# A change to a kernel

A Trainium2 kernel in raw Bass. Each change is traced through the code before it is run; then its result is given, and at the end why.

## The inputs

From the reference program:

~~~python
kernel_name = 'mk_gps_d1_gnn_r8_c8af1e'
~~~

The reference program's inputs, by name, type and shape:

~~~text
x: float32 [8192, 512]
src: int32 [131072]
dst: int32 [131072]
edge_weight: float32 [131072]
L0_gnn_weight: float32 [512, 512]
L0_mix_Wqkv: float32 [512, 1536]
L0_mix_bqkv: float32 [1536]
L0_mix_Pmat: float32 [64, 256]
L0_mix_Wproj: float32 [512, 512]
L0_mix_bproj: float32 [512]
L0_mix_W1: float32 [512, 1024]
L0_mix_b1: float32 [1024]
L0_mix_W2: float32 [1024, 512]
L0_mix_b2: float32 [512]
L0_mix_g1: float32 [512]
L0_mix_be1: float32 [512]
L0_mix_g2: float32 [512]
L0_mix_be2: float32 [512]
L0_ffn_W1: float32 [512, 512]
L0_ffn_b1: float32 [512]
L0_ffn_W2: float32 [512, 512]
L0_ffn_b2: float32 [512]
~~~

## The kernel

This version passes the check below. Parts that the changes do not touch are left out, as marked.

~~~python
import concourse.bass as bass
from concourse import mybir
from contextlib import ExitStack
F32 = mybir.dt.float32
F16 = mybir.dt.float16
I32 = mybir.dt.int32
ALU = mybir.AluOpType
ACT = mybir.ActivationFunctionType
X = mybir.AxisListType.X
P = 128
N, D, E = 8192, 512, 131072
KB = D // P
HEADS, DH, NF = 8, 64, 256
PAIRS = HEADS // 2
HID = 1024
JB = HID // P
EPS = 1e-5
KSUM_EPS = 1e-6
NT = 4
CT = NT * P
CHUNKS = N // CT
VW = DH + 1
WS = 256.0
FS = 2.0 ** 15
PARTS = ((0, 0), (0, 1), (1, 0))
MS = NT * PAIRS
# ... lines 27 to 41 left out
TILES = SUPERS * SUP
GROUPS = SEG * SUP // GT
GSUP = GT // SUP
MMB = 4
# ... lines 46 to 72 left out
B_STEPS = MS + 5
# ... lines 74 to 108 left out
def build(nc, x, src, dst, ew, wgT, wqkv, bqkv, pmat, wproj, bproj, w1, b1, w2, b2, g1, be1, g2, be2,
          f1T, fb1, f2T, fb2, bqkv_c, out):
    xn_d = nc.dram_tensor("xn_d", (N, D), F32).ap()
    h_d = nc.dram_tensor("h_d", (N, 2 * D), F16).ap()
    y_d = nc.dram_tensor("y_d", (N, D), F32).ap()
    agg_d = nc.dram_tensor("agg_d", (BLOCKS * P, D), F32).ap()
# ... lines 115 to 118 left out
    x_v, xn_v, y_v, out_v, agg_v, h_v = rows(x), rows(xn_d), rows(y_d), rows(out), rows(agg_d), rows(h_d)
    qT_v = qT_d.rearrange("p (c k) -> p c k", c=CHUNKS)
    with ExitStack() as ctx:
        def sb(name, shape, dt=F32):
            return ctx.enter_context(nc.sbuf_tensor(name, shape, dt))
        def sem(name):
            return ctx.enter_context(nc.semaphore(name))
        def layer(area, size):
            at = [0]
            def lay(*shape, dt=F32):
                n = 1
                for s in shape:
                    n *= s
                words = n if dt != F16 else n // 2
                a = area[:, at[0]:at[0] + words]
                at[0] += words
                assert at[0] <= size, at[0]
                if dt != F32:
                    a = a.bitcast(dt)
                names = "abcde"[:len(shape)]
                if len(shape) > 1:
                    a = a.rearrange(f"p ({' '.join(names)}) -> p {' '.join(names)}", **dict(zip(names, shape)))
                return a
# ... lines 142 to 148 left out
        pbd = sb("pbd", [P, 2, 2 * NF], F16)
# ... lines 150 to 155 left out
        wproj_s = sb("wproj_s", [P, 2, KB, D], F16)
# ... lines 157 to 175 left out
        at, lay = layer(slots[:, :, :].rearrange("p t f -> p (t f)"), 3 * (TILES + 4))
# ... lines 177 to 181 left out
        runs = lay(2, HALF); firstT = lay(HALF, dt=I32); hi_i = lay(HALF, dt=I32)
        ARENA = 29952
        arena = sb("arena", [P, ARENA])
        at, lay = layer(arena, ARENA)
        wqkv_s = lay(2, KB, 3 * D, dt=F16); wg_s = lay(2, KB, D, dt=F16)
        WEIGHTS_END = at[0]
        xz = lay(NT, D); xn = lay(NT, D)
        hT = lay(2, KB, CT, dt=F16); qT = lay(2, 4, CT, dt=F16); kT = lay(2, 4, CT, dt=F16)
        v = lay(2, NT, HEADS, VW, dt=F16)
        kp = lay(2, 2, NT, 2 * NF, dt=F16)
        tmp = lay(MMB, CT)
        hb = lay(2 * NT, D, dt=F16).rearrange("p (t h) n -> p t h n", h=2)
        picked = lay(SORT_COLS, BLOCKS)
        first = lay(2 * SORT_COLS * BLOCKS, dt=F16)
        at[0] = WEIGHTS_END
        raw = lay(JB * D + KB * HID + KB * D)
        bv_raw = lay(D); bv_h = lay(D, dt=F16)
        srci = lay(COLS, dt=I32); ewf = lay(COLS); lanei = lay(COLS, dt=I32)
        ohb = lay(OHB, COLS, dt=F16)
        count = lay(HALF); firstf = lay(HALF)
        lo_i = lay(HALF, dt=I32); hl = lay(2, HALF, dt=F16)
        samehalf = lay(P); otherhalf = lay(P); upto = lay(P)
        sup_i = lay(SUPERS, dt=I32); sup_f = lay(SUPERS); passed = lay(SUPERS, dt=F16)
        blk_f = lay(SUPERS)
        lane_i = lay(P, dt=I32); blkid_i = lay(BLOCKS, dt=I32); blkid_f = lay(BLOCKS); row_f = lay(2)
        tot = lay(2); toti = lay(2, dt=I32); supn = lay(2); ends = lay(2)
        at[0] = 0
        qTb = lay(2, 4, CT, dt=F16); xnb = lay(NT, D)
        qp = lay(2, 2 * NF); qpT = lay(2, 4, P)
        att = lay(2, D); attT = lay(2, 2, KB, P, dt=F16)
        x1 = lay(NT, D); z2 = lay(NT, D)
        h2T = lay(2, KB, CT, dt=F16); gT = lay(2, JB, CT, dt=F16); tmp_b = lay(MMB, CT)
        oh = lay(2 * SUP, 2, P, dt=F16)
# ... lines 215 to 221 stand in the diff
        f1_s = wproj_s
        f2_s = w1_s[:, :, :, :].rearrange("p h k n -> p (h k n)")[:, 0:2 * KB * D]\
            .rearrange("p (h k n) -> p h k n", h=2, k=KB)
        ps = ctx.enter_context(nc.psum_tensor("ps", [P, 8, 512], F32))
        mm_bank = lambda u: ps[:, u % MMB, :]
# ... lines 227 to 233 stand in the diff
            slots_loaded idle qb_loaded xnb_loaded xb_made qpT_made att_full att_made x1_made z2_made y_made y_stored y3_stored
# ... lines 235 to 241 stand in the diff
         slots_loaded, idle, qb_loaded, xnb_loaded, xb_made, qpT_made, att_full, att_made, x1_made, z2_made, y_made,
# ... lines 243 to 249 stand in the diff
        OUT_CREDIT = NT
        LOADS_W = 4 + 8
        def hold(eng, s, value):
            eng.wait_ge(s, value)
            eng.sem_inc(idle, 1)
# ... lines 255 to 303 left out
        def _(sp):
            cols = lambda a: a.rearrange("(p c) -> p c", p=P)
            wide = lambda w: w.rearrange("(k p) n -> p k n", p=P)
            def raw_at(start, k, n):
                return raw[:, start:start + k * n].rearrange("p (k n) -> p k n", n=n)
            sp.sem_inc(acc_saved, SAVED_CREDIT)
            sp.dma_start(srci, cols(src)).then_inc(loaded_edges, 16)
            sp.dma_start(raw_at(0, KB, 3 * D), wide(wqkv)).then_inc(loaded_w, 16)
            sp.wait_ge(slots_cleared, 1)
            sp.dma_start(slots_d.rearrange("(p t) f -> p t f", p=P), slots[:, 0:TILES, :]).then_inc(zeroed, 16)
            sp.dma_start(ewf, cols(ew)).then_inc(recs_loaded, 16)
            sp.dma_start(dsti, cols(dst)).then_inc(recs_loaded, 16)
            sp.dma_start(raw_at(KB * 3 * D, KB, D), wide(wgT)).then_inc(loaded_w, 16)
            p0 = KB * 4 * D
            sp.wait_ge(consts_made, PBD_CLEARED)
            sp.dma_start(raw[0:DH, p0:p0 + NF], pmat).then_inc(loaded_w, 16)
            sp.dma_start(raw[DH:P, p0 + NF:p0 + 2 * NF], pmat).then_inc(loaded_w, 16)
            for to, of in ((bq, bqkv_c[:, 0:4]), (bk, bqkv_c[:, 4:8]), (g1c, g1), (be1c, be1), (g2c, g2), (be2c, be2),
                           (b1c, b1), (fb1c, fb1)):
                sp.dma_start(to[:, :], of).then_inc(loaded_w, 16)
            sp.dma_start(bv_raw[0:2, :], bqkv[2 * D:3 * D].partition_broadcast(2)).then_inc(loaded_w2, 16)
# ... lines 325 to 331 stand in the diff
            sp.wait_ge(first_split, 1)
            for part in range(2):
                for h in range(2):
# ... lines 335 to 339 left out
            sp.dma_start(xz, x_v[:, 0, :, :]).then_inc(x_loaded, 16)
# ... lines 341 to 349 left out
            sp.dma_start(xz, x_v[:, 1, :, :]).then_inc(x_loaded, 16)
            def a_chunk(i, load=True, last=False):
# ... lines 352 to 356 left out
                if load:
                    sp.wait_ge(tr_full, (i + 1) * TR_A + KB)
                    sp.dma_start(xz, x_v[:, i + 2, :, :]).then_inc(x_loaded, 16)
# ... lines 360 to 372 left out
            sp.dma_start(qTb.rearrange("p h k n -> p (h k n)"), qT_v[:, 0, :]).then_inc(qb_loaded, 16)
            sp.dma_start(xnb, xn_v[:, 0, :, :]).then_inc(xnb_loaded, 16)
            def load_q(i):
                sp.wait_ge(exp_made, (i + 1) * MS + CHUNKS * MS)
                sp.dma_start(qTb.rearrange("p h k n -> p (h k n)"), qT_v[:, (i + 1) % CHUNKS, :]).then_inc(qb_loaded, 16)
            def load_xn(i):
                sp.wait_ge(x1_made, i * NT + NT)
                sp.dma_start(xnb, xn_v[:, (i + 1) % CHUNKS, :, :]).then_inc(xnb_loaded, 16)
            def store_y(i):
                sp.wait_ge(y_made, i * NT + (NT - 1))
                sp.dma_start(y_v[:, i, 0:NT - 1, :], x1[:, 0:NT - 1, :]).then_inc(y_stored, 16)
            def store_y3(i):
                sp.wait_ge(y_made, i * NT + NT)
                sp.dma_start(y_v[:, i, NT - 1, :], y3).then_inc(y3_stored, 16)
# ... lines 387 to 403 left out
            F1, F2, F3 = (sum(seg_plan(True)[0:n]) // AR * AR for n in (NT, MS, B_STEPS))
            with sp.Fori(B1, CHUNKS) as i:
                flush(i, 0, F1)
                store_y(i - 1)
                flush(i, F1, F2)
                load_q(i)
                flush(i, F2, F3)
# ... lines 411 to 437 stand in the diff
                c_load(b + 2, b)
            with sp.Fori(0, CHUNKS // 2 - 2) as r:
                for b in range(2):
# ... lines 441 to 444 left out
                    c_load(i + 4, b)
# ... lines 446 to 449 left out
        def _(pool):
            g = nc.gpsimd
            made = [0]
            def const(ins):
                ins.then_inc(consts_made, 1)
                made[0] += 1
            const(g.memset(raw[:, KB * 4 * D:KB * 4 * D + 2 * NF], 0.0))
# ... lines 457 to 470 left out
            pool.wait_ge(consts_made, made[0])
            const(g.memset(pick[:, P:P + 1], 1.0))
            assert made[0] == EARLY_CONSTS
            def diag(m, base):
                const(g.affine_select(out=m, in_=m, compare_op=ALU.not_equal, fill=1.0, base=base,
# ... lines 476 to 479 left out
            for q in range(4):
                pool.wait_ge(consts_made, made[0])
                const(g.memset(hilo[32 * q:32 * q + 1, :], float(P)))
            pool.wait_ge(consts_made, made[0])
            const(g.affine_select(out=below[:, :], in_=below[:, :], compare_op=ALU.is_gt, fill=0.0, base=0,
                                  pattern=[[1, P]], channel_multiplier=-1))
            halves = upto[0:BLOCKS, :].rearrange("p (a b) -> p a b", a=2)
            const(g.affine_select(out=halves, in_=halves, compare_op=ALU.is_ge, fill=0.0, base=0,
                                  pattern=[[0, 2], [1, BLOCKS]], channel_multiplier=-1))
            pool.wait_ge(consts_made, made[0])
            diag(samehalf, BLOCKS)
            pool.wait_ge(consts_made, made[0])
            diag(samehalf, -BLOCKS)
            assert made[0] == ALL_CONSTS
            pool.wait_ge(recs_loaded, 32)
            g.tensor_copy(rec16[:, :, 2], ewf).then_inc(recs_made, 1)
            g.tensor_copy(rec[:, :, 2].bitcast(I32), dsti).then_inc(recs_made, 1)
            hold(pool, recs_made, 2)
# ... lines 498 to 503 stand in the diff
                g.tensor_copy(stage_rec[:, :, :], rec[:, bass.ds(i * CCOLS, CCOLS), :]).then_inc(staged, 1)
                g.tensor_copy(stage_addr[:, :], addr[:, bass.ds(i * CCOLS, CCOLS)]).then_inc(staged, 1)
# ... lines 506 to 527 left out
            pool.wait_ge(ffn_loaded, 32)
            for m in (f1_raw, f2_raw):
                for k in range(KB):
# ... lines 531 to 542 stand in the diff
                    hold(pool, out_free, i - 1)
# ... lines 544 to 550 stand in the diff
                for b in range(2):
                    i = 2 * r + b
                    add_x(i + 1, 1 - b, r + b)
                    add_bias(i, b)
            add_x(CHUNKS - 1, 1, CHUNKS // 2 - 1)
# ... lines 556 to 558 left out
        def _(act):
            a = nc.scalar
            def weights(to, of, s, scale=WS):
                a.activation(to, of, ACT.Copy, scale=scale).then_inc(s, 1)
# ... lines 563 to 576 stand in the diff
                a.activation(high, of, func, **kw).then_inc(hi_made, 1)
            def z_high(i, k):
                act.wait_ge(tr_full, i * TR_A + (k + 1))
                both(tmp[:, k, :], hT[:, 0, k, :], ps[:, TR0 + k % 2, :], ACT.Identity, bias=be1c[:, k:k + 1],
                     scale=g1c[:, k:k + 1])
            def x_high(i, k):
                act.wait_ge(tr_full, i * TR_A + (KB + k + 1))
                a.activation(xT[:, 0, k, :], ps[:, TR0 + k % 2, :], ACT.Copy).then_inc(hi_made, 1)
            def make_z(i):
                hold(act, z_ready, i + 1)
                for t in range(NT):
                    a.activation(xz[:, t, :], xn[:, t, :], ACT.Identity, bias=shift[:, t:t + 1],
                                 scale=rstd[:, t:t + 1]).then_inc(z_made, 1)
# ... lines 590 to 594 left out
            def a_chunk(i, last=False):
# ... lines 596 to 609 left out
                for part, to, bias in (("q", qT, bq), ("k", kT, bk)):
                    for j in range(4):
                        s = slot((part, j))
                        act.wait_ge(mm_full, mm_a(i, (part, j)))
                        both(s, to[:, 0, j, :], mm_bank(MM_A[part, j]), ACT.Identity, bias=bias[:, j:j + 1],
                             scale=1.0 / WS)
                if not last:
                    make_z(i + 1)
                for t in range(NT):
                    act.wait_ge(mm_full, mm_a(i, ("v", t)))
                    a.activation(v[:, 0, t, :, 0:DH], mm_bank(MM_A["v", t]).rearrange("p (h e) -> p h e", e=DH),
                                 ACT.Copy, scale=1.0 / WS).then_inc(hi_made, 1)
                if not last:
                    for k in range(KB):
                        act.wait_ge(tr_full, (i + 1) * TR_A + (k + 1))
                        s = slot(("z", k))
                        both(s, hT[:, 0, k, :], ps[:, TR0 + k % 2, :], ACT.Identity, bias=be1c[:, k:k + 1],
                             scale=g1c[:, k:k + 1])
# ... lines 628 to 631 left out
                for h in range(PAIRS):
# ... lines 633 to 646 left out
                    a.activation(hb[:, h, 0, :], mm_bank(MM_A["g", h]), ACT.Copy, scale=1.0 / WS).then_inc(hi_made, 1)
# ... lines 648 to 657 left out
            def b_chunk(i):
                first = isinstance(i, int) and i == 0
                for n in range(B_STEPS):
# ... lines 661 to 667 left out
                    if 1 <= n <= MS:
# ... lines 669 to 672 left out
                        a.activation(qpT[:, m % 2, :, :], ps[:, TR0, :], ACT.Copy).then_inc(qpT_made, 1)
                    if ("att", (n - 6) // 4) in TR_B and (n - 6) % 4 == 0:
# ... lines 675 to 678 left out
                        a.activation(attT[:, t % 2, 0, :, :], ps[:, TR0, :], ACT.Copy).then_inc(hi_made, 1)
# ... lines 680 to 703 left out
            def c_chunk(i, b):
                first = isinstance(i, int) and i == 0
                for k in range(KB):
                    act.wait_ge(tr_full, i * KB + (TR_C0 + k + 1))
                    a.activation(z3T[:, 0, k, :], ps[:, Z3_BANKS[k], :], ACT.Copy).then_inc(hi_made, 1)
                for j in range(KB):
                    if not first:
                        hold(act, lo_made, c_val(i - 1, ("f", j)))
                    act.wait_ge(mm_full, mm_f1(i, j))
                    both(tmp_c[:, j, :], fT[:, b, 0, j, :], mm_bank(j), ACT.Gelu, bias=fb1c[:, j:j + 1],
                         scale=1.0 / WS)
# ... lines 715 to 720 left out
        def _(dve):
            vec = nc.vector
            ch = Chain()
            def link(ins):
                ch.step(ins)
                hold(dve, dve_done, ch.value())
# ... lines 727 to 734 left out
            link(vec.memset(slots[:, :, :], 0.0))
            dve.sem_inc(slots_cleared, 1)
# ... lines 737 to 739 left out
            dve.wait_ge(consts_made, EARLY_CONSTS)
# ... lines 741 to 745 left out
            dve.wait_ge(loaded_edges, 16)
            link(vec.tensor_scalar(lanei, srci, P - 1, None, ALU.bitwise_and))
            link(vec.tensor_scalar(srci, srci, 7, None, ALU.logical_shift_right))
            dve.wait_ge(zeroed, 16)
            link(vec.tensor_copy(bucket, srci))
            vec.tensor_copy(rec[:, :, 0], lanei).then_inc(lanes_made, 1)
# ... lines 752 to 759 left out
                        hold(dve, counted, r * OHB + (b + 2 - OHB))
                    one_block(OHB * r + b, b)
            def low(to, of, high, s, scale=WS):
# ... lines 763 to 772 stand in the diff
            link(vec.tensor_copy(count, ps[:, RANK_BANK, :]))
            k, d = 0, 1
            while d < HALF:
                vec.tensor_copy(runs[:, 1 - k, 0:d], runs[:, k, 0:d])
                link(vec.tensor_tensor(runs[:, 1 - k, d:HALF], runs[:, k, d:HALF], runs[:, k, 0:HALF - d], ALU.add))
                k, d = 1 - k, 2 * d
            vec.tensor_tensor(tot[:, 0:1], runs[:, k, HALF - 1:HALF], count[:, HALF - 1:HALF], ALU.add)\
# ... lines 780 to 782 left out
            link(vec.tensor_scalar(toti[:, 0:1], ps[:, 6, 0:1], float(SUP_EDGES - 1), None, ALU.add))
            link(vec.tensor_scalar(toti[:, 1:2], toti[:, 0:1], 8, None, ALU.logical_shift_right))
            vec.tensor_scalar(supn[:, 0:1], toti[:, 1:2], 1.0, None, ALU.max).then_inc(dve_setup, 1)
            dve.wait_ge(pe_setup, 2)
            link(vec.tensor_copy(ends[:, 0:1], ps[:, 4, 0:1]))
            link(vec.tensor_tensor(ends[:, 1:2], ends[:, 0:1], supn[:, 0:1], ALU.subtract))
            link(vec.scalar_tensor_tensor(ends[:, 1:2], ends[:, 1:2], float(SUP_EDGES), tot[:, 1:2],
                                          ALU.mult, ALU.add))
            vec.tensor_scalar(passed[0:BLOCKS, :], sup_f[0:BLOCKS, :], ends[0:BLOCKS, 0:1], None, ALU.is_ge)
            vec.tensor_scalar(firstf, runs[:, k, :], ends[:, 1:2], None, ALU.add).then_inc(dve_setup, 1)
# ... lines 793 to 797 left out
            link(vec.tensor_copy(firstT, ps[:, 0, :]))
# ... lines 799 to 801 left out
            link(vec.tensor_scalar(lo_i, firstT, P - 1, None, ALU.bitwise_and))
            vec.tensor_copy(hl[:, 0, :], hi_i)
            vec.tensor_copy(hl[:, 1, :], lo_i).then_inc(first_split, 1)
            dve.wait_ge(loaded_w2, 64)
            link(vec.tensor_scalar(bv_raw[0:2, :], bv_raw[0:2, :], WS, None, ALU.mult))
            link(vec.tensor_copy(bv_h[0:2, :], bv_raw[0:2, :]))
            link(vec.scalar_tensor_tensor(bv2[:, :], bv_h[0:2, :], row_f[0:2, 0:1], bv_raw[0:2, :],
                                          ALU.mult, ALU.subtract))
            dve.wait_ge(weights_high, 6)
# ... lines 811 to 823 stand in the diff
                if p == 0:
                    ins = vec.tensor_scalar(vpe[:, :], mv[:, :, 1], EPS, None, ALU.add)
                elif p == 1:
                    ins = vec.tensor_scalar(guess[:, :], vpe[:, :].bitcast(I32), 1, None, ALU.logical_shift_right)
                elif p == 2:
                    ins = vec.tensor_scalar(rstd[:, :].bitcast(I32), guess[:, :], -1.0, float(0x5F3759DF),
                                            ALU.mult, ALU.add)
                elif p % 3 == 0:
                    ins = vec.scalar_tensor_tensor(half_vy[:, :], rstd[:, :], -0.5, rstd[:, :], ALU.mult, ALU.mult)
                elif p % 3 == 1:
                    ins = vec.tensor_tensor(half_vy[:, :], half_vy[:, :], vpe[:, :], ALU.mult)
                else:
                    ins = vec.scalar_tensor_tensor(rstd[:, :], half_vy[:, :], 1.5, rstd[:, :], ALU.add, ALU.mult)
                ch.step(ins)
                norm_at["root"] = ch.value()
            def statistics(of):
                for t in range(NT):
                    last = vec.bn_stats(stats[:, t, :], of[:, t, :])
                link(last)
                for t in range(NT):
                    last = vec.bn_aggr(mv[:, t, :], stats[:, t, :])
                link(last)
            def apply(to, of):
                hold(dve, dve_done, norm_at["root"])
                for t in range(NT):
                    last = vec.tensor_scalar(to[:, t, :], of[:, t, :], mv[:, t, 0:1], rstd[:, t:t + 1],
                                             ALU.subtract, ALU.mult)
                return last
            def normalise(to, of):
# ... lines 853 to 878 left out
            def rank(i, r):
                hold(dve, rank_full, i * SORT_STEPS + (r + 1))
                settle()
                vec.tensor_tensor(picked, ps[:, RANK_BANK, :].rearrange("p (c b) -> p c b", b=BLOCKS),
                                  onehot[:, r % 2, :, :], ALU.mult).then_inc(rank_free, 1)
# ... lines 884 to 887 left out
            def z_low(i, k, slot, value):
                hold(dve, hi_made, value)
                vec.tensor_tensor(hT[:, 1, k, :], tmp[:, slot, :], hT[:, 0, k, :], ALU.subtract).then_inc(lo_made, 1)
# ... lines 891 to 901 left out
            def kv_add(i, h):
                hold(dve, kv_full, i * PAIRS + (h + 1))
                to = kv[:, 2 * h:2 * h + 2, :, :].rearrange("p h c e -> p (h c e)")
                vec.scalar_tensor_tensor(to, ps[:, KV_BANK, 0:4 * VW], 1.0 / (FS * float(NF) ** 0.5), to,
                                         ALU.mult, ALU.add).then_inc(kv_free, 1)
            def a_chunk(i, last=False):
                mm, hi, lo, tm = A_LAST if last else A_BODY
                high = lambda key: a_val(1, i, key, last)
# ... lines 910 to 928 left out
                for t in range(NT):
                    hold(dve, hi_made, high(("v", t)))
                    vec.scalar_tensor_tensor(v[:, 1, t, :, 0:DH],
                                             mm_bank(MM_A["v", t]).rearrange("p (h e) -> p h e", e=DH), 1.0 / WS,
                                             v[:, 0, t, :, 0:DH], ALU.mult, ALU.subtract).then_inc(lo_made, 1)
# ... lines 934 to 943 left out
                def g_low(h):
                    hold(dve, hi_made, high(("g", h)))
                    vec.scalar_tensor_tensor(hb[:, h, 1, :], mm_bank(MM_A["g", h]), 1.0 / WS, hb[:, h, 0, :],
                                             ALU.mult, ALU.subtract).then_inc(lo_made, 1)
                for h in range(PAIRS):
# ... lines 949 to 961 left out
                    if h == PAIRS - 1:
# ... lines 963 to 966 left out
                        vec.scalar_tensor_tensor(addr[:, bass.ds(i * CCOLS, CCOLS)], posl, float(TILES), post,
                                                 ALU.mult, ALU.add).then_inc(addr_made, 1)
# ... lines 969 to 992 left out
            def make_oh(s, b):
                for t in range(SUP):
                    c = s * SUP + t
                    w = slots16[:, bass.ds(c, 1), 2:4].rearrange("p a h -> p (a h)")
                    last = vec.scalar_tensor_tensor(
# ... lines 998 to 1000 left out
            def seg_sum(i, k):
# ... lines 1002 to 1005 left out
                vec.scalar_tensor_tensor(acc[:, k % AR, :], acc[:, (k - 1) % AR, :], keep[:, bass.ds(s, 1)],
                                         ps[:, SEG0 + k % 2, :], ALU.mult, ALU.add).then_inc(acc_made, 1)
# ... lines 1008 to 1012 left out
            def norm_part(i, t, p):
# ... lines 1014 to 1027 left out
                elif p == 11:
                    vec.tensor_scalar(z2[:, t, :], x1[:, t, :], mv[:, t, 0:1], y, ALU.subtract, ALU.mult)\
                        .then_inc(z2_made, 1)
                    return
                elif p % 2:
                    ins = vec.scalar_tensor_tensor(vpe[:, c], y, y, half_vy[:, c], ALU.mult, ALU.mult)
                else:
                    ins = vec.scalar_tensor_tensor(y, vpe[:, c], 1.5, y, ALU.add, ALU.mult)
# ... lines 1036 to 1043 left out
            def add_b2(i, a, b):
                hold(dve, z2_made, i * NT + b)
                to = x1[:, a:b, :]
                if b == NT:
                    to = y3.rearrange("p (t n) -> p t n", t=1)
# ... lines 1049 to 1052 left out
            def b_chunk(i, with_seg):
                first = isinstance(i, int) and i == 0
                todo = seg_plan(with_seg)
                done = [0]
                def fill(n):
                    for _ in range(n):
                        seg(i, done[0])
                        done[0] += 1
                for n in range(B_STEPS):
# ... lines 1062 to 1067 left out
                    if 3 <= n < MS + 3:
# ... lines 1069 to 1076 left out
                        vec.tensor_tensor(att[:, t % 2, h * P:(h + 1) * P].rearrange("p (h e) -> p h e", e=DH),
                                          att_out[:, :, 0:DH], rden[:, m, :].unsqueeze(2).broadcast_to([P, 2, DH]),
                                          ALU.mult).then_inc(att_made, 1)
# ... lines 1080 to 1091 left out
                    if n >= 8 and n % 4 == 0:
# ... lines 1093 to 1099 left out
                        vec.scalar_tensor_tensor(x1[:, t, :], bank_b(i, u), 1.0 / WS, xnb[:, t, :],
                                                 ALU.mult, ALU.add).then_inc(x1_made, 1)
# ... lines 1102 to 1126 left out
                    if n >= 6 and (n - 6) % 4 == 0 and (n - 6) // 4 < NT:
                        t = (n - 6) // 4
                        hold(dve, hi_made, b_val(i, ("att", t)))
                        vec.tensor_tensor(attT[:, t % 2, 1, :, :].rearrange("p k n -> p (k n)"), ps[:, TR0, :],
                                          attT[:, t % 2, 0, :, :].rearrange("p k n -> p (k n)"), ALU.subtract)\
                            .then_inc(lo_made, 1)
                for part, to, count_, u0 in (("h", h2T, KB, 0), ("up", gT, JB, KB)):
# ... lines 1134 to 1136 left out
                    for k in range(count_):
                        hold(dve, hi_made, b_val(i, (part, k)))
                        vec.tensor_tensor(to[:, 1, k, :], tmp_b[:, (u0 + k) % MMB, :], to[:, 0, k, :], ALU.subtract)\
                            .then_inc(lo_made, 1)
                        fill(todo[B_STEPS + u0 + k])
# ... lines 1142 to 1146 left out
            link(vec.memset(slots[:, TILES:TILES + 4, :], 0.0))
# ... lines 1148 to 1154 left out
            low(flat(f1_s[:, 1]), flat(f1_raw), flat(f1_s[:, 0]), ffn_low)
            low(flat(f2_s[:, 1]), flat(f2_raw), flat(f2_s[:, 0]), ffn_low)
            for t in range(NT):
                take_down(CHUNKS - 1, t)
            dve.wait_ge(ffn_low, 2)
# ... lines 1160 to 1167 stand in the diff
                statistics(yb[:, b, :, :])
            def put_z3(i, b, first=False):
                if not first:
                    hold(dve, tr_full, i * KB + TR_C0)
                apply(z3, yb[:, b, :, :]).then_inc(z3_made, 1)
                hold(dve, z3_made, i + 1)
            def z3_low(i):
                for k in range(KB):
                    hold(dve, hi_made, c_val(i, ("z", k)))
                    vec.tensor_tensor(z3T[:, 1, k, :], ps[:, Z3_BANKS[k], :], z3T[:, 0, k, :], ALU.subtract)\
                        .then_inc(lo_made, 1)
            def f_low(i, b, j):
                hold(dve, hi_made, c_val(i, ("f", j)))
                vec.tensor_tensor(fT[:, b, 1, j, :], tmp_c[:, j, :], fT[:, b, 0, j, :], ALU.subtract)\
                    .then_inc(lo_made, 1)
            def put_out(i, b, t):
                if t == 0:
                    hold(dve, x2b_made, i + 1)
# ... lines 1186 to 1194 stand in the diff
                        f_low(i + 1, 1 - b, p // 3)
                    if p == ROOT - 3:
                        put_out(i, b, 0)
                put_z3(i + 2, b)
# ... lines 1199 to 1205 stand in the diff
            C_LINKS = 2 + ROOT
            alone(0, 0, first=True)
            z3_low(0)
            alone(1, 1)
            for j in range(KB):
# ... lines 1211 to 1218 stand in the diff
                f_low(CHUNKS - 1, 1, j)
            for i in range(CHUNKS - 2, CHUNKS):
                for t in range(NT):
                    put_out(i, i % 2, t)
        @block.tensor
        def _(pe):
# ... lines 1225 to 1233 left out
            pe.wait_ge(consts_made, EARLY_CONSTS)
# ... lines 1235 to 1245 left out
            pe.wait_ge(consts_made, ALL_CONSTS)
# ... lines 1247 to 1299 left out
            def a_bank(key, i, last):
# ... lines 1301 to 1307 left out
                late = last and u >= MMB
                if name in ("q", "k"):
                    pe.wait_ge(hi_made, a_val(1, j, (name, k), late))
                elif name in ("v", "g"):
                    pe.wait_ge(lo_made, a_val(2, j, (name, k), late))
# ... lines 1313 to 1315 left out
            def a_chunk(i, last=False):
# ... lines 1317 to 1338 left out
                for h in range(PAIRS):
                    for t in range(NT):
                        bank = a_bank(("e", NT * h + t), i, last)
                        mm3(bank, [(both(kT, h, slice(t * P, (t + 1) * P)), both(pbd, al))]).then_inc(mm_full, 1)
# ... lines 1343 to 1381 left out
            def b_chunk(i, with_seg):
                first = isinstance(i, int) and i == 0
                table = MM_B1 if first else MM_B
                todo = seg_plan(with_seg)
                done = [0]
                def fill(n):
                    for _ in range(n):
                        seg(i, done[0])
                        done[0] += 1
                def take(key):
                    u = table[key]
                    if u < MMB:
                        if not first:
                            pe.wait_ge(hi_made, b_val(i - 1, ("up", JB - MMB + u)))
# ... lines 1396 to 1424 left out
                pe.wait_ge(qb_loaded, i * 16 + 16)
                for n in range(B_STEPS):
                    if n < MS:
                        t, h = n // PAIRS, n % PAIRS
                        bank = take(("e", n))
                        mm3(bank, [(both(qTb, h, slice(t * P, (t + 1) * P)), both(pbd, al))]).then_inc(mm_full, 1)
                    if not first and n in DOWN_AT[:-1]:
# ... lines 1432 to 1438 stand in the diff
                        bank = take_tr(("q", m))
# ... lines 1440 to 1446 stand in the diff
                        m = n - 2
                        pe.wait_ge(qpT_made, i * MS + (m + 1))
                        if m >= 1:
                            pe.wait_ge(att_made, i * MS + m)
                        h = m % PAIRS
                        for e in range(2):
                            for c in range(2):
# ... lines 1454 to 1459 stand in the diff
                        bank = take_tr(("att", t))
                        for k in range(KB):
                            ins = tr(bank[:, k * P:(k + 1) * P], att[:, t % 2, k * P:(k + 1) * P], ident[:, :])
                        ins.then_inc(tr_full, 1)
                    if n >= 7 and (n - 7) % 4 == 0 and (n - 7) // 4 < NT:
                        t = (n - 7) // 4
                        pe.wait_ge(lo_made, b_val(i, ("att", t)))
                        mm3(take(("proj", t)),
                            [([attT[:, t % 2, p, k, :] for p in range(2)], both(wproj_s, k, al)) for k in range(KB)])\
                            .then_inc(mm_full, 1)
                pe.wait_ge(z2_made, i * NT + NT)
                for k in range(KB):
                    transposes(take_tr(("h", k)), z2, k)
                    fill(todo[B_STEPS + k])
                pe.wait_ge(lo_made, b_val(i, ("h", KB - 1)))
                for j in range(JB):
                    mm3(take(("up", j)), [(both(w1_s, k, slice(j * P, (j + 1) * P)), both(h2T, k, al))
                                          for k in range(KB)]).then_inc(mm_full, 1)
                    fill(todo[B_STEPS + KB + j])
# ... lines 1479 to 1481 left out
            pe.wait_ge(lo_made, b_val(CHUNKS - 1, ("up", JB - 1)))
# ... lines 1483 to 1546 left out
~~~

## The check

Each version is built for the chip and then run in the instruction-level simulator with its race detector on. The run must end, and the outputs must be finite and agree with the reference within bounds. A version can fail by a data race, a semaphore race, a deadlock, NaN or inf, wrong values, a read of memory that it has not written, or a refusal by the build. The simulator fills memory that was never written with NaN and refuses most reads of bytes that still belong to an earlier tile. The race detector takes semaphore waits and drains, with what follows from them, as order. Queue order serves between TensorE's matmuls and transposes, except in the row-tile case below; on another engine it does not order a compute instruction's write after an earlier compute instruction's read, whatever the distance. It also counts as data races, when nothing orders them, two engines on one PSUM bank and 32-partition quadrant, reads included; two matmuls from different row tiles of one tiling mode into one bank and quadrant; and two Pool instructions in which different Q7 cores both read or both write the same 16 partitions, the cores being counted from each operand's start partition. A wait on an engine's compute instruction covers its earlier compute instructions. Most reads of SBUF or PSUM bytes last written under another tensor's name are refused, padding included.

## Change 1, to the kernel above

~~~diff
--- before.py
+++ after.py
@@ -215,7 +215,7 @@
         acc = lay(AR, D); y3 = lay(D)
         ring = lay(GS, GT, 2 * D, dt=F16)
         at[0] = 0
-        aggb = lay(2, NT, D); yb = lay(2, NT, D); xb = lay(2, NT, D)
+        xb = lay(2, NT, D); yb = lay(2, NT, D); aggb = lay(2, NT, D)
         outb = lay(2, NT, D); z3 = lay(NT, D)
         z3T = lay(2, KB, CT, dt=F16); fT = lay(4, KB, CT, dt=F16); tmp_c = lay(MMB, CT)
         fT = fT.rearrange("p (b h) k n -> p b h k n", b=2)
@@ -227,7 +227,7 @@
         TR0, KV_BANK, RANK_BANK, ATT_BANK, SEG0 = 4, 6, 7, 5, 6
         F2_BANKS, Z3_BANKS = (6, 7, 0, 1), (4, 5, 2, 3)
         att_out = ps[:, ATT_BANK, 0:2 * VW].rearrange("p (h e) -> p h e", e=VW)
-        names = """loaded_edges loaded_w loaded_w2 consts_made zeroed slots_cleared recs_loaded lanes_made recs_made weights_high weights_low
+        names = """loaded_edges loaded_w loaded_w2 consts_made zeroed slots_cleared recs_loaded lanes_made recs_made scaled weights_high weights_low first_low
             counted onehot_made pe_setup dve_setup dve_done first_split first_stored setup_left
             x_loaded xn_made xn_stored z_ready z_made first_loaded q_stored h_stored mm_full tr_full hi_made lo_made
             tmp_made max_made exp_made kv_full kv_free rank_full rank_free addr_made staged scattered phase_done
@@ -235,7 +235,7 @@
             brow_loaded dst_staged oh_made seg_full acc_made acc_saved agg_stored ffn_loaded tril_made ffn_high
             ffn_low x2_made x2b_made yx_made z3_made out_made out_stored out_free""".split()
         S = {n: sem(n) for n in names}
-        (loaded_edges, loaded_w, loaded_w2, consts_made, zeroed, slots_cleared, recs_loaded, lanes_made, recs_made, weights_high, weights_low,
+        (loaded_edges, loaded_w, loaded_w2, consts_made, zeroed, slots_cleared, recs_loaded, lanes_made, recs_made, scaled, weights_high, weights_low, first_low,
          counted, onehot_made, pe_setup, dve_setup, dve_done, first_split, first_stored, setup_left,
          x_loaded, xn_made, xn_stored, z_ready, z_made, first_loaded, q_stored, h_stored, mm_full, tr_full, hi_made, lo_made,
          tmp_made, max_made, exp_made, kv_full, kv_free, rank_full, rank_free, addr_made, staged, scattered, phase_done,
@@ -243,7 +243,8 @@
          y_stored, y3_stored, brow_loaded, dst_staged, oh_made, seg_full, acc_made, acc_saved, agg_stored, ffn_loaded, tril_made,
          ffn_high, ffn_low, x2_made, x2b_made, yx_made, z3_made, out_made, out_stored, out_free) = S.values()
         gathered = [sem(f"gathered{s}") for s in range(GS)]
-        c_loaded = [sem(f"c_loaded{s}") for s in range(2)]
+        yx_loaded = [sem(f"yx_loaded{s}") for s in range(2)]
+        agg_loaded = [sem(f"agg_loaded{s}") for s in range(2)]
         SEG_CREDIT = GS * GSUP
         ACC_CREDIT = 2
         SAVED_CREDIT = AR
@@ -325,7 +326,7 @@
             sp.dma_start(brow[:, 0, :], bproj.partition_broadcast(P)).then_inc(brow_loaded, 16)
             sp.dma_start(brow[:, 1, :], b2.partition_broadcast(P)).then_inc(brow_loaded, 16)
             sp.wait_ge(weights_high, 3)
-            sp.wait_ge(weights_low, 3)
+            sp.wait_ge(first_low, 3)
             sp.dma_start(raw_at(0, KB, HID), wide(w1)).then_inc(loaded_w2, 16)
             sp.dma_start(raw_at(KB * HID, JB, D), wide(w2)).then_inc(loaded_w2, 16)
             sp.dma_start(raw_at(KB * HID + JB * D, KB, D), wide(wproj)).then_inc(loaded_w2, 16)
@@ -411,27 +412,36 @@
                 load_xn(i)
                 store_y3(i - 1)
                 flush(i, F3, SEG)
+            def yx_load(i, b):
+                sp.dma_start(xb[:, b, :, :], x_v[:, i, :, :]).then_inc(yx_loaded[b], 16)
+                sp.dma_start(yb[:, b, :, :], y_v[:, i, :, :]).then_inc(yx_loaded[b], 16)
+            sp.wait_ge(qb_loaded, 16 * (CHUNKS + 1))
+            sp.wait_ge(xnb_loaded, 16 * (CHUNKS + 1))
+            sp.wait_ge(z2_made, CHUNKS * NT)
+            sp.wait_ge(y_stored, 16 * (CHUNKS - 1))
+            sp.wait_ge(y3_stored, 16 * (CHUNKS - 1))
+            for b in range(2):
+                yx_load(b, b)
             store_y(CHUNKS - 1)
             store_y3(CHUNKS - 1)
             sp.wait_ge(y_stored, 16 * CHUNKS)
             sp.wait_ge(y3_stored, 16 * CHUNKS)
             sp.wait_ge(agg_stored, 16 * BLOCKS)
-            sp.wait_ge(qb_loaded, 16 * (CHUNKS + 1))
-            sp.wait_ge(xnb_loaded, 16 * (CHUNKS + 1))
             sp.sem_inc(phase_done, 1)
             sp.wait_ge(phase_done, 9)
             sp.dma_start(brow[:, 0, :], fb2.partition_broadcast(P)).then_inc(brow_loaded, 16)
+            def agg_load(i, b):
+                sp.dma_start(aggb[:, b, :, :], agg_v[:, i, :, :]).then_inc(agg_loaded[b], 16)
             def c_load(i, b):
-                sp.dma_start(yb[:, b, :, :], y_v[:, i, :, :]).then_inc(c_loaded[b], 16)
-                sp.dma_start(xb[:, b, :, :], x_v[:, i, :, :]).then_inc(c_loaded[b], 16)
-                sp.dma_start(aggb[:, b, :, :], agg_v[:, i, :, :]).then_inc(c_loaded[b], 16)
+                yx_load(i, b)
+                agg_load(i, b)
             def c_store(i, b):
                 sp.wait_ge(out_made, i * NT + (OUT_CREDIT + NT))
                 sp.dma_start(out_v[:, i, :, :], outb[:, b, :, :]).then_inc(out_stored, 16)
                 sp.wait_ge(out_stored, i * 16 + 16)
                 sp.sem_inc(out_free, 1)
-            c_load(0, 0)
-            c_load(1, 1)
+            agg_load(0, 0)
+            agg_load(1, 1)
             for b in range(2):
                 sp.wait_ge(z3_made, b + 1)
                 sp.wait_ge(x2b_made, b + 1)
@@ -498,6 +508,18 @@
             g.tensor_tensor(rec16[:, :, 3], ewf, rec16[:, :, 2], ALU.subtract).then_inc(recs_made, 1)
             pool.wait_ge(recs_made, 3)
             pool.wait_ge(lanes_made, 1)
+            flat = lambda w: w.rearrange("p k n -> p (k n)")
+            c0, c1, c2 = KB * 3 * D, KB * 4 * D, KB * HID + JB * D
+            pool.wait_ge(weights_high, 3)
+            for to, of, high in (
+                    (flat(wqkv_s[:, 1]), raw[:, 0:c0], flat(wqkv_s[:, 0])),
+                    (flat(wg_s[:, 1]), raw[:, c0:c1], flat(wg_s[:, 0])),
+                    (pbd[:, 1, :], raw[:, c1:c1 + 2 * NF], pbd[:, 0, :])):
+                g.tensor_tensor(to, of, high, ALU.subtract).then_inc(first_low, 1)
+            pool.wait_ge(weights_high, 6)
+            g.tensor_tensor(flat(wproj_s[:, 1]), raw[:, c2:c2 + KB * D], flat(wproj_s[:, 0]), ALU.subtract)\
+                .then_inc(first_low, 1)
+            pool.wait_ge(first_low, 4)
             pool.sem_inc(setup_left, 1)
             with pool.Fori(0, CHUNKS) as i:
                 hold(pool, addr_made, i + 1)
@@ -531,12 +553,14 @@
                     tri = m[:, k, k * P:(k + 1) * P]
                     g.affine_select(out=tri, in_=tri, compare_op=ALU.is_ge, fill=0.0, base=0, pattern=[[1, P]],
                                     channel_multiplier=-1).then_inc(tril_made, 1)
+            def add_x(i, b, r):
+                hold(pool, yx_loaded[b], r * 32 + 32)
+                g.tensor_tensor(yb[:, b, :, :], yb[:, b, :, :], xb[:, b, :, :], ALU.add).then_inc(yx_made, 1)
+            for b in range(2):
+                add_x(b, b, 0)
             pool.sem_inc(phase_done, 1)
             pool.wait_ge(phase_done, 9)
             pool.wait_ge(brow_loaded, 48)
-            def add_x(i, b, r):
-                hold(pool, c_loaded[b], r * 48 + 48)
-                g.tensor_tensor(yb[:, b, :, :], yb[:, b, :, :], xb[:, b, :, :], ALU.add).then_inc(yx_made, 1)
             def add_bias(i, b):
                 hold(pool, x2_made, i * NT + NT)
                 if not (isinstance(i, int) and i < 2):
@@ -544,7 +568,6 @@
                 g.tensor_tensor(outb[:, b, :, :], yb[:, b, :, :], brow[:, 0, :].unsqueeze(1).broadcast_to([P, NT, D]), ALU.add)\
                     .then_inc(x2b_made, 1)
             for i in range(2):
-                add_x(i, i, 0)
                 add_bias(i, i)
             add_x(2, 0, 1)
             with pool.Fori(1, CHUNKS // 2 - 1) as r:
@@ -563,14 +586,19 @@
             act.wait_ge(loaded_w, 16 * LOADS_W)
             c0, c1 = KB * 3 * D, KB * 4 * D
             flat = lambda w: w.rearrange("p k n -> p (k n)")
-            weights(flat(wqkv_s[:, 0]), raw[:, 0:c0], weights_high)
-            weights(flat(wg_s[:, 0]), raw[:, c0:c1], weights_high)
+            a.activation(raw[:, 0:c1], raw[:, 0:c1], ACT.Copy, scale=WS).then_inc(scaled, 1)
+            act.wait_ge(scaled, 1)
+            weights(flat(wqkv_s[:, 0]), raw[:, 0:c0], weights_high, 1.0)
+            weights(flat(wg_s[:, 0]), raw[:, c0:c1], weights_high, 1.0)
             weights(pbd[:, 0, :], raw[:, c1:c1 + 2 * NF], weights_high, 1.0)
             act.wait_ge(loaded_w2, 64)
             c0, c1 = KB * HID, KB * HID + JB * D
+            wproj_raw = raw[:, c1:c1 + KB * D]
+            a.activation(wproj_raw, wproj_raw, ACT.Copy, scale=WS).then_inc(scaled, 1)
             weights(flat(w1_s[:, 0]), raw[:, 0:c0], weights_high)
             weights(flat(w2_s[:, 0]), raw[:, c0:c1], weights_high)
-            weights(flat(wproj_s[:, 0]), raw[:, c1:c1 + KB * D], weights_high)
+            act.wait_ge(scaled, 2)
+            weights(flat(wproj_s[:, 0]), wproj_raw, weights_high, 1.0)
             act.wait_ge(setup_left, 2)
             def both(t_slot, high, of, func, **kw):
                 a.activation(t_slot, of, func, **kw).then_inc(tmp_made, 1)
@@ -763,10 +791,6 @@
                 vec.scalar_tensor_tensor(to, of, scale, high, ALU.mult, ALU.subtract).then_inc(s, 1)
             flat = lambda w: w.rearrange("p k n -> p (k n)")
             c0, c1 = KB * 3 * D, KB * 4 * D
-            dve.wait_ge(weights_high, 3)
-            low(flat(wqkv_s[:, 1]), raw[:, 0:c0], flat(wqkv_s[:, 0]), weights_low)
-            low(flat(wg_s[:, 1]), raw[:, c0:c1], flat(wg_s[:, 0]), weights_low)
-            low(pbd[:, 1, :], raw[:, c1:c1 + 2 * NF], pbd[:, 0, :], weights_low, 1.0)
             dve.wait_ge(counted, BLOCKS + 1)
             vec.memset(runs[:, 0, 0:1], 0.0)
             vec.tensor_copy(runs[:, 0, 1:HALF], ps[:, RANK_BANK, 0:HALF - 1])
@@ -811,13 +835,12 @@
             c0, c1 = KB * HID, KB * HID + JB * D
             low(flat(w1_s[:, 1]), raw[:, 0:c0], flat(w1_s[:, 0]), weights_low)
             low(flat(w2_s[:, 1]), raw[:, c0:c1], flat(w2_s[:, 0]), weights_low)
-            low(flat(wproj_s[:, 1]), raw[:, c1:c1 + KB * D], flat(wproj_s[:, 0]), weights_low)
-            dve.wait_ge(weights_low, 6)
+            dve.wait_ge(weights_low, 2)
             dve.wait_ge(first_stored, 64)
             dve.sem_inc(setup_left, 1)
             dve.wait_ge(setup_left, 2)
-            vec.memset(v[:, 0, :, :, :], 1.0)
-            link(vec.memset(v[:, 1, :, :, :], 0.0))
+            vec.memset(v[:, 0, :, :, DH:VW], 1.0)
+            link(vec.memset(v[:, 1, :, :, DH:VW], 0.0))
             def root_part(p):
                 if p:
                     hold(dve, dve_done, norm_at["root"])
@@ -1160,8 +1183,9 @@
             dve.wait_ge(oh_made, SUPERS + 2)
             dve.sem_inc(phase_done, 1)
             dve.wait_ge(phase_done, 9)
-            def take_sum(i, b):
+            def take_sum(i, b, r):
                 hold(dve, yx_made, i + 1)
+                hold(dve, agg_loaded[b], r * 16 + 16)
                 for t in range(NT):
                     vec.tensor_tensor(yb[:, b, t, :], aggb[:, b, t, :], yb[:, b, t, :], ALU.add).then_inc(x2_made, 1)
                 hold(dve, x2_made, i * NT + NT)
@@ -1186,9 +1210,9 @@
                 hold(dve, mm_full, mm_f2(i, t))
                 vec.scalar_tensor_tensor(outb[:, b, t, :], ps[:, F2_BANKS[t], :], 1.0 / WS,
                                          outb[:, b, t, :], ALU.mult, ALU.add).then_inc(out_made, 1)
-            def c_chunk(i, b):
+            def c_chunk(i, b, r):
                 z3_low(i + 1)
-                take_sum(i + 2, b)
+                take_sum(i + 2, b, r + 1)
                 for p in range(ROOT):
                     root_part(p)
                     if p % 3 == 1:
@@ -1199,7 +1223,7 @@
                 for t in range(1, NT):
                     put_out(i, b, t)
             def alone(i, b, first=False):
-                take_sum(i, b)
+                take_sum(i, b, 0)
                 for p in range(ROOT):
                     root_part(p)
                 put_z3(i, b, first)
@@ -1211,8 +1235,8 @@
                 f_low(0, 0, j)
             with dve.Fori(0, CHUNKS // 2 - 1) as r:
                 ch.enter(r, 2 * C_LINKS)
-                c_chunk(2 * r, 0)
-                c_chunk(2 * r + 1, 1)
+                c_chunk(2 * r, 0, r)
+                c_chunk(2 * r + 1, 1, r)
             ch.leave(CHUNKS // 2 - 1)
             z3_low(CHUNKS - 1)
             for j in range(KB):
@@ -1432,7 +1456,8 @@
                         if n == DOWN_AT[0]:
                             pe.wait_ge(lo_made, b_val(i - 1, ("up", JB - 1)))
                         down(i - 1, DOWN_AT.index(n), take(("down", DOWN_AT.index(n))))
-                    fill(min(1, todo[n]))
+                    late = 0 if n == B_STEPS - 1 else min(1, todo[n])
+                    fill(todo[n] - late)
                     if 1 <= n <= MS:
                         m = n - 1
                         pe.wait_ge(exp_made, i * MS + (CHUNKS * MS + m + 1))
@@ -1440,7 +1465,6 @@
                         for r in range(4):
                             ins = tr(bank[:, r * P:(r + 1) * P], qp[:, m % 2, r * P:(r + 1) * P], ident[:, :])
                         ins.then_inc(tr_full, 1)
-                    fill(max(0, todo[n] - 1))
                     if not first and n == DOWN_AT[-1]:
                         down(i - 1, NT - 1, take(("down", NT - 1)))
                     if 2 <= n < MS + 2:
@@ -1454,6 +1478,7 @@
                                 ins = mm(att_out[:, e, :], qpT[:, m % 2, e * 2 + c, :], kv[:, 2 * h + e, c, :],
                                          start=(c == 0), stop=(c == 1))
                         ins.then_inc(att_full, 1)
+                    fill(late)
                     if n >= 6 and (n - 6) % 4 == 0 and (n - 6) // 4 < NT:
                         t = (n - 6) // 4
                         pe.wait_ge(att_made, i * MS + (t * PAIRS + PAIRS))
~~~

### Trace

1. Diff in order.
- Arena phase C: `xb` and `aggb` swap offsets.
- Semaphores: `scaled`, `first_low` added; `c_loaded` split into `yx_loaded`, `agg_loaded`.
- SP setup: `weights_low` 3 becomes `first_low` 3.
- SP end of phase B: early `xb`/`yb` loads; `agg_load` stays after `phase_done`.
- Pool setup: four low-half subtractions before `setup_left`.
- Pool phase C: `add_x(0)`, `add_x(1)` move before `phase_done`.
- ACT: `raw` scaled in place; three Copies use scale 1.0.
- DVE setup: four `low` calls removed; `weights_low` 6 becomes 2; the `v` memsets shrink to `DH:VW`.
- DVE phase C: `take_sum` also waits on `agg_loaded`.
- PE `b_chunk`: segment fills move within a step.

2. Names. The string reads `recs_made scaled weights_high weights_low first_low`, and the tuple has the same order, so unpacking by `S.values()` is aligned. Four semaphores more are a small growth.

3. Offsets in words. Phase B: `qTb` 0–2048, `xnb` 2048–4096, `qp` to 5120, `qpT` to 6144, `att` to 7168, `attT` to 8192, `x1` to 10240, `z2` to 12288. Phase C now: `xb` 0–4096, `yb` 4096–8192, `aggb` 8192–12288. The total is unchanged, and `outb` still starts at 12288.

4. Can the early `xb` load hit a live `qTb` or `xnb`? `load_q(i)` waits for all exponentials of chunk i, which follow the matmuls reading `qTb`; `load_xn` waits `x1_made`. Their final wrapped loads are closed by `qb_loaded` and `xnb_loaded` at `16 * (CHUNKS + 1)`. Both halves of `xb` are free.

5. Can the early `yb` load hit live `qp`, `qpT`, `att` or `attT`? The gate is `z2_made` at 64. `z2` of t=3 follows `x1` of t=3 (DVE n=20), which consumes proj t=3. PE issues that matmul at n=19, after its last q transpose (n=16), attention matmul (n=17) and att transpose (n=18). Completion of the later PE instruction covers those reads. ACT's and DVE's writes feed these PE instructions. The region is dead.

6. DRAM side: the load takes y chunks 0 and 1. At the wait only stores up to chunk 14 have been issued, so `16 * (CHUNKS - 1)` on both store semaphores is their full count and cannot be filled by chunk 15. `x1` still holds chunk 15's y while it is stored; `aggb`, lying over it, is loaded only after `y_stored` is complete and `phase_done` is 9. This is ordered.

7. Does SP's added wait make a cycle? The last flush for chunk 15 already needs segment sums that DVE produces through the end of `b_chunk`; z2 needs nothing that SP issues later. Pool's adds wait for loads issued before SP's own `phase_done` increment. No cycle appears.

8. Phase C counts. Two loads per buffer give 32: `add_x(b, b, 0)` waits 32, `add_x(2, 0, 1)` waits 64. At r=1, b=0 buffer 1 waits 64 for chunk 3; b=1 buffer 0 waits 96 for chunk 4. The last, `add_x(15, 1, 7)`, waits 256. For `agg_loaded`, r=0 takes chunk 2 at 32; r=6 takes chunks 14 and 15 at 128. `z3_made` and `x2b_made` gate reloads for the printed first pair, so no later DMA can fill an earlier wait there; Pool's `x2b_made` also covers its read of `xb`. The loop's own waits are left out, but its calls are unchanged.

9. Setup, ACT. `raw[:, 0:8192]` holds wqkv and wgT; `loaded_w` 192 is all 12 loads. The in-place scale increments `scaled`, and `act.wait_ge(scaled, 1)` precedes the Copies. The pbd part 8192–8704 is not scaled, matching its 1.0. Second round: w1 0–4096, w2 4096–8192, wproj 8192–10240. Only wproj is scaled, and DVE's w1/w2 lows still multiply by `WS`. `scaled` 2 precedes the wproj Copy. Multiplying by 256 is exact barring range limits, so values agree.

10. Setup, Pool. `weights_high` 3 covers the scale and high halves. Each subtraction is fp32 minus fp16 into fp16, a form already used for `rec16`, in SBUF on all 128 partitions from partition 0. `first_low` 3 then releases SP's overwrite of `raw`, so the old pbd reads finish before wproj lands. The fourth waits `weights_high` 6, hence `scaled` 2. Pool waits `first_low` 4 before `setup_left`.

11. Is there a setup deadlock? Pool needs `lanes_made`, which DVE gives after slot clearing and edge loading, without waiting for any weight load. DVE then needs `loaded_w2` 64: four loads, released after `first_low` 3. DVE no longer waits for the first lows. The chain is acyclic. Lines 335–339, which guard the first `xz` load, and PE's setup waits are left out; `setup_left` 2 now covers both engines.

12. `v`: columns 0–63 of both halves are written by ACT and DVE for every chunk before PE uses them; only column 64 needs the memset. ACT's write is after its `setup_left` 2 and touches other bytes than DVE's memset. No unwritten read follows.

13. PE fills. For `todo[n]` = 1 the segment moves from before the q transposes to after the attention matmul of m=n-2. That matmul waits `att_made` for item n-3, which DVE makes at its step n. Could DVE want this segment before making it? That would deadlock, and depends on where DVE calls `fill` within step n; those lines are left out. If DVE fills after its attention product, the move is safe.

14. Conversely, with `todo[n]` = 2 or 3, PE's earlier fills need the accumulation two back, which at three is DVE's step n-1; that step rests on PE steps already issued. At n=20, `late` is 0, so that step's segments all stay before its down product. Banks 6 and 7 keep their alternation and counts.

15. Weighing. No printed line yields a race, bad count or unwritten read. The riskiest new access is the `yb` load over `attT`, closed by `sp.wait_ge(z2_made, CHUNKS * NT)`. The remaining doubt is a deadlock from step 13, possible only if DVE's unseen fill precedes its attention product. The forecast is a pass.

Verdict before the run: it passes the check (chance of passing: 72 in 100).

### Result

The version passed the check.

## Why change 1 passed

A near version was refused by the build:

~~~text
ValueError: I-1288: Engine Pool is invalid for TensorScalarPtr instruction. Must be DVE. A scalar_tensor_tensor runs only on the Vector engine (DVE), and the compiler refuses the program. Use nc.vector.scalar_tensor_tensor
  line 1565, in kernel: build(nc, *aps.values(), out)
  line 459, in build: @block.gpsimd
  line 518, in _: g.scalar_tensor_tensor(to, of, WS if n < 2 else 1.0, high, ALU.mult, ALU.subtract)\
~~~

From that version to this one (the hunks that bear on the fault; 2 others are left out):

~~~diff
--- before.py
+++ after.py
@@ -512,13 +512,12 @@
             c0, c1, c2 = KB * 3 * D, KB * 4 * D, KB * HID + JB * D
             pool.wait_ge(weights_high, 3)
-            for n, (to, of, high) in enumerate((
+            for to, of, high in (
                     (flat(wqkv_s[:, 1]), raw[:, 0:c0], flat(wqkv_s[:, 0])),
                     (flat(wg_s[:, 1]), raw[:, c0:c1], flat(wg_s[:, 0])),
-                    (pbd[:, 1, :], raw[:, c1:c1 + 2 * NF], pbd[:, 0, :]))):
-                g.scalar_tensor_tensor(to, of, WS if n < 2 else 1.0, high, ALU.mult, ALU.subtract)\
-                    .then_inc(first_low, 1)
+                    (pbd[:, 1, :], raw[:, c1:c1 + 2 * NF], pbd[:, 0, :])):
+                g.tensor_tensor(to, of, high, ALU.subtract).then_inc(first_low, 1)
             pool.wait_ge(weights_high, 6)
-            g.scalar_tensor_tensor(flat(wproj_s[:, 1]), raw[:, c2:c2 + KB * D], WS, flat(wproj_s[:, 0]),
-                                   ALU.mult, ALU.subtract).then_inc(first_low, 1)
+            g.tensor_tensor(flat(wproj_s[:, 1]), raw[:, c2:c2 + KB * D], flat(wproj_s[:, 0]), ALU.subtract)\
+                .then_inc(first_low, 1)
             pool.wait_ge(first_low, 4)
             pool.sem_inc(setup_left, 1)
@@ -588,12 +587,17 @@
             c0, c1 = KB * 3 * D, KB * 4 * D
             flat = lambda w: w.rearrange("p k n -> p (k n)")
-            weights(flat(wqkv_s[:, 0]), raw[:, 0:c0], weights_high)
-            weights(flat(wg_s[:, 0]), raw[:, c0:c1], weights_high)
+            a.activation(raw[:, 0:c1], raw[:, 0:c1], ACT.Copy, scale=WS).then_inc(scaled, 1)
+            act.wait_ge(scaled, 1)
+            weights(flat(wqkv_s[:, 0]), raw[:, 0:c0], weights_high, 1.0)
+            weights(flat(wg_s[:, 0]), raw[:, c0:c1], weights_high, 1.0)
             weights(pbd[:, 0, :], raw[:, c1:c1 + 2 * NF], weights_high, 1.0)
             act.wait_ge(loaded_w2, 64)
             c0, c1 = KB * HID, KB * HID + JB * D
+            wproj_raw = raw[:, c1:c1 + KB * D]
+            a.activation(wproj_raw, wproj_raw, ACT.Copy, scale=WS).then_inc(scaled, 1)
             weights(flat(w1_s[:, 0]), raw[:, 0:c0], weights_high)
             weights(flat(w2_s[:, 0]), raw[:, c0:c1], weights_high)
-            weights(flat(wproj_s[:, 0]), raw[:, c1:c1 + KB * D], weights_high)
+            act.wait_ge(scaled, 2)
+            weights(flat(wproj_s[:, 0]), wproj_raw, weights_high, 1.0)
             act.wait_ge(setup_left, 2)
             def both(t_slot, high, of, func, **kw):
~~~

The new Pool subtractions could most easily have broken the change. The low half of a weight is `WS * raw - high`, which DVE formed in one `scalar_tensor_tensor`. Moved to Pool in that form, the kernel gives no program: "Engine Pool is invalid for TensorScalarPtr instruction. Must be DVE". The rule comes from the message.

What keeps this version legal is `g.tensor_tensor(to, of, high, ALU.subtract)`, a two-input form that Pool already uses for `rec16[:, :, 3]`. It has no multiply, so the scale moves to ACT: `a.activation(raw[:, 0:c1], raw[:, 0:c1], ACT.Copy, scale=WS)`. `act.wait_ge(scaled, 1)` orders that write before the Copies, now at 1.0, that make the high halves. `pool.wait_ge(weights_high, 3)` covers the scaling too, since ACT increments `weights_high` after waiting on `scaled`. For wproj, `act.wait_ge(scaled, 2)` and `pool.wait_ge(weights_high, 6)` do the same. `raw[:, c1:c1 + 2 * NF]` (pbd) and w1 and w2 stay unscaled; DVE's lows for w1 and w2 still carry `WS`.

The near run shows only the build refusal. What a missing `scaled` wait would do is not run.

On a chip. No chip run of this version is shown, and a pass in the simulator leaves that open.

The trace in hindsight. The forecast was right. Step 10 decided the build risk: it matched the Pool subtraction to the `rec16` form and tied it to `weights_high` 3 and 6, and step 9 closed the in-place scaling. Step 11 has one slip: of the four `loaded_w2` loads only w1, w2 and wproj are issued after `first_low` 3, and `bv_raw` is issued before that wait. The count of 64 still needs all four, so its conclusion stands. The recount agrees: `raw[:, 0:8192]`, `loaded_w` 12 × 16 = 192, `z2_made` 64, 15 stores before chunk 15, `yx_loaded` up to 256 and `agg_loaded` up to 128.

Step 13 rested on left-out DVE lines; the pass settles its deadlock doubt for the simulator. Step 11 left the `xz` guard and PE's setup waits unseen, and the pass settles those likewise. Step 7's account of segment sums, and step 14's of accumulation order, also lean on unprinted lines.

To carry over. When fused arithmetic moves from DVE to Pool, check that Pool accepts the instruction form itself. If a scale must be split off to another engine, check that each consumer waits for the scaled data and that no operand is scaled twice or left out.
